# A change to a kernel

A Trainium2 kernel in raw Bass. Each change is traced through the code before it is run; then its result is given, and at the end why.

## The kernel

This version passes the check below. Parts that the changes do not touch are left out, as marked.

~~~python
import math
from contextlib import ExitStack
import concourse.bass as bass
from concourse import mybir
F32 = mybir.dt.float32
F16 = mybir.dt.float16
I32 = mybir.dt.int32
U32 = mybir.dt.uint32
ALU = mybir.AluOpType
ACT = mybir.ActivationFunctionType
X_AXIS = mybir.AxisListType.X
P = 128
BANK = 512
LN_EPS = 1e-5
MASKED = -1000000000.0
def build(nc, x, ctxT, mask, WqT, bq, Wk, bk, Wv, bv, w_routerT, gate_up, down, w_gateT, w_upT, w_downT,
          fm_wT, fm_b, fc_wT, fc_b, centroidsT, expert_biases, Ws_up, Ws_down, W_up, W_down, out):
    TOK, D = x.shape
    NB, _, S2 = ctxT.shape
    NT = TOK // P
    TPB = NT // NB
    KC = D // P
    SL = S2 - P
    QS = float(D) ** -0.5
    E0, _, F2 = gate_up.shape
    F0 = F2 // 2
    FC0 = F0 // P
    E1, _, F1 = W_up.shape
    TOP1 = 8
    HD = fm_b.shape[0]
    NH = D // HD
    FD = 2 * HD
    HG = P // FD
    NG = NH // HG
    NX0 = 31
    COLS0 = 32
    NX1 = 192
    assert NX0 >= E0 - 1 + TOK // P and NX1 >= E1 - 1 + TOK * TOP1 // P
    RING = 8
    GROUPS0, GROUPS1 = COLS0 // RING, NX1 // RING
    scaled0 = nc.dram_tensor("scaled0", [TOK, D], F32).ap()
    routed0 = nc.dram_tensor("routed0", [NX0 * P, D], F32).ap()
    XW = D + 2 * E1
    PAY = 4
    SUMS = 8
    QROWS = P + TOK
    FAR = float(1 << 15)
    DUMPS = RING * P
    AHEAD = 16
    KEEP = 46
    HELD = 24
    queue1 = nc.dram_tensor("queue1", [E1 * QROWS, XW], F32).ap()
    routed1 = nc.dram_tensor("routed1", [DUMPS + TOK * TOP1, D], F32).ap()
    ctx = ExitStack()
    with ctx:
        def sb(name, shape, dt=F32):
            return ctx.enter_context(nc.sbuf_tensor(name, shape, dt))
        sems = {}
        STEPS = {}
        for shared, names in (
            ("attention0_psum", ("xn1T_ps", "s0_ps", "p0T_ps", "attn0_ps")),
            ("ffn0_psum", ("lg0_ps", "gate0_ps", "rank0_ps", "up0_ps", "ffn0_ps")),
            ("attention0_sbuf", ("xn1T", "p0", "p0T")),
            ("ffn0_sbuf", ("sg0", "th0")),
            ("softmax0_steps", ("s0", "nm0", "rinv0")),
            ("norm2_steps", ("x1", "stats2", "mv2", "var2", "xn2")),
            ("router0_steps", ("lg0", "best0", "best_i0", "top0", "sel0", "sgd0", "score0", "xs0")),
            ("hidden0_steps", ("ha0", "h0")),
            ("counts0_steps", ("rank0", "sel_sum0")),
            ("projection1_psum", ("invT_ps", "fc_ps", "xn4T_ps", "lg1_ps", "ffn1_ps", "rank1_ps")),
            ("query1_psum", ("xn3T_ps", "qf_ps")),
            ("norm3_steps", ("x2", "stats3", "mv3", "var3", "xn3", "x2b")),
            ("norm4_steps", ("x3", "stats4", "mv4", "var4", "xn4")),
            ("router1_steps", ("hs1", "biased", "best1", "rep1", "sel1", "sig_d1", "place1", "sig1")),
            ("weights1_steps", ("w_exp1", "w_sig", "w_sel", "w_sum")),
            ("shares1_steps", ("w_sume", "w_inv")),
            ("keys1_steps", ("key1", "sel_sum1", "slots1", "slot1")),
            ("places1_psum", ("count1_ps", "end1_ps", "expert1_ps", "row1_ps")),
            ("places1_steps", ("count1", "ntiles1", "tiles1", "start1", "began1", "active1", "origin1", "first1", "shift1",
                               "row1", "row_of1", "expert_of1")),
            ("gates1_steps", ("idx_y", "w_col")),
            ("route_psum", ("count_ps", "base_ps", "end_ps", "row_ps")),
            ("route_steps", ("count", "ntiles", "end", "key_all", "key", "slot_i", "hi_i", "hi", "lo_", "lo")),
        ):
            for i, name in enumerate(names):
                STEPS[name] = (shared, i + 1, len(names))
        def tiles0(k):
            return (NX0 - k + RING - 1) // RING
        def turns0(n):
            return RING - 1 if isinstance(n, int) and n == GROUPS0 - 1 else RING
        LATER = {}
        for k in range(RING):
            LATER[f"x1_in{k}"] = (f"rows_out{k}", 16 * tiles0(k))
        for i in range(4):
            LATER[f"sums_in{i}"] = (f"w0_in{i}", 32 * ((NX0 - i + 3) // 4))
# ... lines 96 to 99 left out
        for name, before in (("x1T_ps", "x0T_ps"), ("x1T", "x0T"), ("up1_ps", "eg0_ps"), ("w_now", "sg0x"), ("h1T", "e0T"),
                             ("dn1_ps", "dn0"), ("y1_1", "y0")):
            LATER[name] = (before, NX0)
        def S(name):
            name = STEPS[name][0] if name in STEPS else name
            name = LATER[name][0] if name in LATER else name
            if name not in sems:
                sems[name] = ctx.enter_context(nc.semaphore(name))
            return sems[name]
        def nth(name, n):
            if name in LATER:
                return n + LATER[name][1]
            if name not in STEPS:
                return n
            _, step, steps = STEPS[name]
            return n * steps + (step - steps)
        def some(n):
            return not (isinstance(n, int) and n <= 0)
        X = sb("X", [P, NT, D])
# ... lines 119 to 156 left out
        keys1 = sb("keys1", [P, E1])
        slots8 = sb("slots8", [P, TOP1])
        slot1 = sb("slot1", [P, NT * TOP1], I32)
        pos1 = sb("pos1", [1, NX1])
        expert_rep = sb("expert_rep", [E1, P])
# ... lines 162 to 185 left out
        R = sb("R", [P, E1 * KC * P + E1 * D])
        Q = sb("Q", [P, 11264])
        def carver(region, at=0):
            where = [at]
            def take(*dims):
                n = 1
                for d in dims:
                    n *= d
                v = region[:, where[0]:where[0] + n]
                where[0] += n
                if len(dims) == 2:
                    v = v.rearrange("p (a b) -> p a b", a=dims[0])
                if len(dims) == 3:
                    v = v.rearrange("p (a b c) -> p a b c", a=dims[0], b=dims[1])
                if len(dims) == 4:
                    v = v.rearrange("p (a b c d) -> p a b c d", a=dims[0], b=dims[1], c=dims[2])
                return v
            return take
        r = carver(R)
        WB = 4
        ffn_at = WB * (KC * F2 + FC0 * D) - (2 * KC * F0 + FC0 * D)
        expert_w = [(r(KC, F2), r(FC0, D)) for _ in range(WB)]
        r = carver(R, ffn_at)
        wg, wu, wd = r(KC, F0), r(KC, F0), r(FC0, D)
        wr = r(KC, E0)
        cT = r(NB, KC, S2)
        cL = r(NB, KC, SL * HG)
        wk, wq, wv = r(KC, D), r(KC, D), r(KC, D)
        bkc, bqc, bvb = r(KC), r(KC), r(D)
        kT = r(NB, KC, S2)
        qk = r(NB, KC, S2)
        bqk = r(NB, S2)
        v0 = r(NB, 2, D)
        msk = r(TPB, S2)
        xn1, xn1T, s0, p0, p0T = r(D), r(KC, P), r(S2), r(2, P), r(2, P)
        xn2, xn2T, xs0 = r(D), r(KC, P), r(D)
        th0, a0, h0 = r(F0), r(F0), r(FC0, P)
        g0, y0 = r(RING, D), r(RING, D)
        x0T, sg0, e0T = r(2, KC, P), r(2, F0), r(2, FC0, P)
        key0 = r(NT, E0)
        head_at = r(HG, SL)
        one_lo0 = r(4 * P // 2).bitcast(F16).rearrange("p (k n) -> p k n", k=4)
        one_hi0 = r(4 * COLS0 // 2).bitcast(F16).rearrange("p (k n) -> p k n", k=4)
        NUP = E1 * KC * F1
        w_up1 = R[:, 0:NUP].rearrange("p (e c f) -> p e c f", e=E1, c=KC)
        w_dn1 = R[:, NUP:NUP + E1 * D].rearrange("p (e d) -> p e d", e=E1)
        LATE = 24
        r = carver(R, NUP + (E1 - LATE) * D)
        prob = r(2, S2 * HG)
        probT, leftT = r(2, HG, P), r(2, P)
        ofT, oT, inv_wide = r(NG, P), r(NG, P), r(NH, FD)
        th1, hs1T = r(P), r(P)
        yg_even, xn3, xn3T, qf = r(D), r(D), r(KC, P), r(2, NG, P)
        q = carver(Q)
        kbd, vb, vl = q(NB, NH, S2), q(NB, NH, FD), q(NB, NH, FD)
        fcw, wsu, wsd, cen = q(NG, D), q(KC, F1), q(D), q(KC, E1)
        fcb, ebb = q(D), q(E1)
        fm2, fmr, fmc, fmk = q(2, P), q(P), q(1), q(1)
        xn4T = q(KC, P)
        pay = q(PAY, XW)
        q = carver(Q)
        g1, y1 = q(RING, XW), q(RING, D)
        x1T, w_now, h1T = q(2, KC, P), q(2, KC, F1), q(4, P)
        active1, began1, row_at = q(NX1), q(NX1), q(NX1)
        sums1 = R[:, 0:SUMS * TOP1 * D].rearrange("p (n k d) -> p n k d", n=SUMS, k=TOP1)
        PS = ctx.enter_context(nc.psum_tensor("PS", [P, 8, BANK], F32))
        def bank(b):
            return PS[:, b, :]
        x_t = x.rearrange("(t p) d -> p t d", p=P)
        out_t = out.rearrange("(t p) d -> t p d", p=P)
        block = ctx.enter_context(nc.Block())
        def chunks(a):
            return a.rearrange("(c p) n -> p c n", p=P)
        def tile_loop(eng, body):
            body(0)
            with eng.Fori(1, NT - 1, 1) as t:
                body(t)
            body(NT - 1)
        def group_loop(eng, groups, body):
            body(0)
            with eng.Fori(1, groups - 1, 1) as n:
                body(n)
            body(groups - 1)
        def xn4(t):
            return pay[:, t % PAY, 0:D]
        def yg(u):
            return yg_odd[:, :] if u % 2 else yg_even
        def row(ap, t):
            return ap[:, bass.ts(t, 1), :].rearrange("p a d -> p (a d)")
        @block.sync
        def _(sp):
            for b in range(NB):
                sp.dma_start(cT[:, b], chunks(ctxT[b])).then_inc(S("ctx_in"), 16)
            for dst, src in ((wk, Wk), (wq, WqT), (wv, Wv)):
                sp.dma_start(dst, chunks(src)).then_inc(S("ctx_in"), 16)
            sp.dma_start(bkc, bk).then_inc(S("ctx_in"), 16)
            sp.dma_start(bqc, bq).then_inc(S("ctx_in"), 16)
            sp.dma_start(bvb, bv.partition_broadcast(P)).then_inc(S("ctx_in"), 16)
# ... lines 284 to 296 left out
            queue1_pads = queue1.rearrange("(e r) d -> r e d", e=E1)[0:P]
            sp.wait_ge(S("pads_made"), 1)
            for t in range(NT):
                sp.wait_ge(S("xs0"), nth("xs0", t + 1))
                sp.dma_start(scaled0[t * P:(t + 1) * P, :], xs0).then_inc(S("xs0_stored"), 16)
                at = slice(t * E1 // NT, (t + 1) * E1 // NT)
                sp.dma_start(queue1_pads[:, at], pads[:, :].unsqueeze(1).broadcast_to([P, E1 // NT, XW])).then_inc(S("pads_in"), 16)
            sp.wait_ge(S("expert_row"), 1)
            def load0(n, k):
                j = n * RING + k
                if isinstance(n, int) and n == 0 and k in (2, 3):
                    sp.wait_ge(S(f"rows_in{k - 2}"), 16)
                if some(j - WB + 1):
                    sp.wait_ge(S("dn0"), j - WB + 1)
                e = sp.value_load(expert_of[0:1, bass.ts(j, 1)], min_val=0, max_val=E0 - 1)
                gu, dn = expert_w[k % WB]
                sp.dma_start(gu, gate_up[bass.ts(e, 1), :, :].rearrange("a (c p) f -> p (a c) f", p=P)).then_inc(S(f"w0_in{k % WB}"), 16)
                sp.dma_start(dn, down[bass.ts(e, 1), :, :].rearrange("a (c p) f -> p (a c) f", p=P)).then_inc(S(f"w0_in{k % WB}"), 16)
            def out0(n, k):
                sp.wait_ge(S("y0"), n * RING + k + 1)
                sp.dma_start(routed0[bass.ts(n * RING + k, P), :], y0[:, k]).then_inc(S(f"rows_out{k}"), 16)
            def experts0(n):
                for k in range(RING):
                    if k < turns0(n):
                        load0(n, k)
                    if k >= WB:
                        out0(n, k - WB)
                    elif not (isinstance(n, int) and n == 0):
                        out0(n - 1, k + RING - WB)
            group_loop(sp, GROUPS0, experts0)
            for k in range(RING - WB, turns0(GROUPS0 - 1)):
                out0(GROUPS0 - 1, k)
            sp.wait_ge(S("y0"), NX0)
            for k in range(RING):
                sp.wait_ge(S(f"rows_out{k}"), 16 * tiles0(k))
                sp.wait_ge(S(f"rows_in{k}"), 16 * GROUPS0)
            sp.wait_ge(S("setup1_done"), 1)
            EB = 8
            for i in range(2):
                sp.wait_ge(S(f"yg{i}"), 16)
            for e in range(0, E1, EB):
                for c in range(KC):
                    sp.dma_start(w_up1[:, e:e + EB, c], W_up[e:e + EB, c * P:(c + 1) * P].rearrange("e p f -> p e f")).then_inc(S("w1_in"), 16)
            for e in range(0, E1, EB):
                if e == E1 - LATE:
                    sp.wait_ge(S("attention1_done"), 1)
                sp.dma_start(w_dn1[:, e:e + EB], W_down[e:e + EB].rearrange("e f d -> f e d")).then_inc(S("w1_in"), 16)
            for i in range(PAY):
                sp.wait_ge(S(f"queued{i}"), 16 * TOP1 * (NT // PAY))
            sp.wait_ge(S("pads_in"), 16 * NT)
            sp.wait_ge(S("row_of1"), nth("row_of1", 1))
            for j in range(NX1):
                if j % RING == 0:
                    _, at = nc.values_load_multi_w_load_instructions(row_of[0:1, j:j + RING], engines=(sp.engine,), min_val=0, max_val=E1 * QROWS - P,
                                                                     skip_runtime_bounds_check_because="the row names whole tiles of the regions alone")
                k = j % RING
                if j >= RING:
                    sp.wait_ge(S("x1T_ps"), nth("x1T_ps", j - RING + 1))
                    sp.wait_ge(S("w_col"), nth("w_col", j - RING + 1))
                sp.dma_start(g1[:, k, :], queue1[bass.ds(at[k], P), :]).then_inc(S(f"x1_in{k}"), 16)
            for k in range(RING):
                sp.wait_ge(S(f"placed{k}"), nth(f"placed{k}", 16 * (NX1 // RING)))
            for t in range(NT):
                if t >= SUMS:
                    sp.wait_ge(S("final"), t - SUMS + 1)
                sp.dma_start(sums1[:, t % SUMS], routed1[DUMPS + t * P * TOP1:DUMPS + (t + 1) * P * TOP1, :].rearrange("(p k) d -> p k d", k=TOP1)).then_inc(S(f"sums_in{t % SUMS}"), 16)
            sp.wait_ge(S("out_stored"), 16 * NT)
        def route_totals(pe, E, L):
            pe.wait_ge(S("sel_total"), L + 1)
            pe.matmul(bank(0)[0:E, 0:1], sel_sum[:, 0:E], ones16[:, 0:1], start=True, stop=True).then_inc(S("count_ps"), 1)
        def route_bases(pe, E, L):
            pe.wait_ge(S("tiles"), 2 * (L + 1))
            pe.matmul(bank(1)[:, 0:E], tiles16[0:E, 1:1 + P], tri[0:E, 0:E], start=True, stop=True).then_inc(S("base_ps"), 1)
            pe.matmul(bank(2)[0:E, 0:1], triinc[0:E, 0:E], tiles16[0:E, 0:1], start=True, stop=True).then_inc(S("end_ps"), 1)
        def route_row(pe, E, NX, L):
            pe.wait_ge(S("ended"), L + 1)
            pe.matmul(bank(3)[0:1, 0:NX], ones16[0:E, 0:1], ended[0:E, 0:NX], start=True, stop=True).then_inc(S("row_ps"), 1)
        def scalar_makes(k, L):
            return L == 1 and k % 2 == 1
        def route_vector(dve, key, one_lo, one_hi, E, NX, per, L):
            n = NT * per
            dve.wait_ge(S("count_ps"), nth("count_ps", L + 1))
            dve.tensor_copy(tiles_of[0:E, 0:1], bank(0)[0:E, 0:1]).then_inc(S("count"), 1)
            dve.wait_ge(S("count"), nth("count", L + 1))
            dve.tensor_scalar(small[0:E, 0:NT], step128[0:E, :], tiles_of[0:E, 0:1], 0.0, ALU.is_lt, ALU.add,
                              accum_out=tiles_of[0:E, 1:2]).then_inc(S("ntiles"), 1)
            dve.wait_ge(S("ntiles"), nth("ntiles", L + 1))
            dve.tensor_copy(tiles16[0:E, 0:1], tiles_of[0:E, 1:2]).then_inc(S("tiles"), 1)
            dve.tensor_scalar(tiles16[0:E, 1:1 + P], ones16[0:E, :], tiles_of[0:E, 1:2], None, ALU.mult).then_inc(S("tiles"), 1)
            dve.wait_ge(S("base_ps"), nth("base_ps", L + 1))
            dve.tensor_scalar(base[:, 0:E], bank(1)[:, 0:E], float(P), 1.0, ALU.mult, ALU.add).then_inc(S("base"), 1)
            dve.wait_ge(S("end_ps"), nth("end_ps", L + 1))
            dve.tensor_copy(tiles_of[0:E, 2:3], bank(2)[0:E, 0:1]).then_inc(S("end"), 1)
            dve.wait_ge(S("end"), nth("end", L + 1))
            dve.tensor_scalar(ended[0:E, 0:NX], iota16[0:E, 0:NX], tiles_of[0:E, 2:3], None, ALU.is_ge).then_inc(S("ended"), 1)
            dve.wait_ge(S("base"), L + 1)
            dve.tensor_tensor(key, rank[:, :, 0:E], base[:, 0:E].unsqueeze(1).broadcast_to([P, NT, E]), ALU.add).then_inc(S("key_all"), 1)
            dve.wait_ge(S("key_all"), nth("key_all", L + 1))
            dve.tensor_tensor(key, key, sel[:, :, 0:E], ALU.mult).then_inc(S("key"), 1)
            dve.wait_ge(S("key"), nth("key", L + 1))
            if per == 1:
# ... lines 398 to 428 left out
                def tile8(t):
                    pair4(2 * t, t)
                    pair4(2 * t + 1, t)
# ... lines 432 to 438 left out
        def _(pe):
# ... lines 440 to 499 left out
            def logits0(t):
                pe.wait_ge(S("xn2T"), t + 1)
                for c in range(KC):
                    i = pe.matmul(bank(4)[:, D:D + E0], xn2T[:, c, :], wr[:, c, :], start=(c == 0), stop=(c == KC - 1))
                i.then_inc(S("lg0_ps"), 1)
# ... lines 505 to 566 left out
            def key_features(b):
                for g in range(NG):
                    i = pe.matmul(bank(5 + g // 2)[:, (g % 2) * S2:(g % 2 + 1) * S2], fm2[:, g % 2, :], cT[:, b, g // 2, :], start=True, stop=True)
                i.then_inc(S("kf_ps"), 1)
            def value_features(b, g):
                pe.matmul(bank(7)[:, g * P:(g + 1) * P], cT[:, b, g // 2, 0:P], fm2[:, g % 2, :], start=True, stop=False)
                i = pe.matmul(bank(7)[:, g * P:(g + 1) * P], ones_row[:, :], fmr[0:1, :], start=False, stop=True)
                if g == NG - 1:
                    i.then_inc(S("vf_ps"), 1)
            def left_features(b, g):
                pe.matmul(bank(1)[0:SL * HG, g * P:(g + 1) * P], cL[:, b, g // 2, :], fm2[:, g % 2, :], start=True, stop=False)
                i = pe.matmul(bank(1)[0:SL * HG, g * P:(g + 1) * P], ones_row[:, 0:SL * HG], fmr[0:1, :], start=False, stop=True)
                if g == NG - 1:
                    i.then_inc(S("vl_ps"), 1)
            def pair4(i):
                for k in range(4):
                    pe.wait_ge(S("one_hi"), 4 * i + k + 1)
                    pe.matmul(bank(4)[:, 0:COLS0], one_lo0[:, k, :], one_hi0[:, k, 0:COLS0], start=(i == 0 and k == 0), stop=(i == NT // 4 - 1 and k == 3)).then_inc(S("pair"), 1)
            def keep_clock(n, b=3):
                for _ in range(n):
                    pe.matmul(bank(b)[:, 0:P], ident[:, :], ident[:, :], start=True, stop=True)
# ... lines 588 to 651 left out
            pe.wait_ge(S("vl"), 1)
            keep_clock(7)
            x0_T(0, 0)
            group_loop(pe, GROUPS0, experts0)
            expert_down0(GROUPS0 - 1, turns0(GROUPS0 - 1) - 1)
            keep_clock(3)
            pe.wait_ge(S("sg0x"), NX0)
            pe.wait_ge(S("x0T"), NX0)
            pe.wait_ge(S("y0"), NX0)
            for b in range(1, NB):
                key_features(b)
                for g in range(NG):
                    value_features(b, g)
                    keep_clock(1)
                for g in range(NG):
                    left_features(b, g)
                    keep_clock(1)
            pe.wait_ge(S("small1_in"), 16 * 6)
            def xn3_T(u):
                pe.wait_ge(S("xn3"), nth("xn3", u + 1))
                if u >= 2:
                    pe.wait_ge(S("leftT"), NG * (u - 1))
                elif u == 1:
                    pe.wait_ge(S("qf"), 1)
                for c in range(KC):
                    i = pe.transpose(bank(5)[:, c * P:(c + 1) * P], xn3[:, c * P:(c + 1) * P], ident[:, :])
                i.then_inc(S("xn3T_ps"), 1)
            def features(u):
                pe.wait_ge(S("xn3T"), u + 1)
                if u >= 1:
                    pe.wait_ge(S("leftT"), NG * (u - 1) + 1)
                for g in range(NG):
                    i = pe.matmul(bank(5)[:, g * P:(g + 1) * P], fm2[:, g % 2, :], xn3T[:, g // 2, :], start=True, stop=True)
                i.then_inc(S("qf_ps"), 1)
            def scores1(t, g):
                s = 2 * (g % 2)
                b = t // TPB
                pe.wait_ge(S("qf"), t + 1)
                if some(NG * t + g - 1):
                    pe.wait_ge(S("prob"), NG * t + g - 1)
                for h in (0, 2, 1, 3):
                    own = slice(P // 2 * (h // 2), P // 2 * (h // 2) + P // 2)
                    i = pe.matmul(bank(s + h // 2)[:, (h % 2) * S2:(h % 2 + 1) * S2], qf[own, t % 2, g, :], kbd[own, b, HG * g + h, :], start=True, stop=True)
                i.then_inc(S("s1_ps"), 1)
            def probs1_T(t, g):
# ... lines 697 to 706 left out
                if g == 0 and t + 1 < NT:
                    pe.wait_ge(S("xn3T"), t + 2)
                if g == 1 and t + 1 < NT:
                    pe.wait_ge(S("qf"), t + 2)
                pe.transpose(bank(5)[0:SL * HG, 0:P], prob[:, p, P * HG:S2 * HG], ident[:, :]).then_inc(S("leftT_ps"), 1)
            def attend1(t, g):
# ... lines 713 to 722 left out
                for h in range(HG):
                    i = pe.matmul(o[FD * h:FD * (h + 1), :], vb[:, b, HG * g + h, :], probT[:, p, h, :], start=False, stop=True, skip_group_check=True)
                i.then_inc(S("o_ps"), 1)
            def inv_T(t):
                pe.wait_ge(S("inv_wide"), t + 1)
# ... lines 728 to 733 left out
            def project(t):
                pe.wait_ge(S("of"), t + 1)
                for g in range(NG):
                    i = pe.matmul(bank(7)[:, 0:D], ofT[:, g, :], fcw[:, g, :], start=(g == 0), stop=(g == NG - 1))
                i.then_inc(S("fc_ps"), 1)
            def xn4_T(t):
                pe.wait_ge(S("xn4"), nth("xn4", t + 1))
                for c in range(KC):
                    i = pe.transpose(bank(7)[:, c * P:(c + 1) * P], xn4(t)[:, c * P:(c + 1) * P], ident[:, :])
                i.then_inc(S("xn4T_ps"), 1)
# ... lines 744 to 750 left out
            def shared1(t):
                pe.wait_ge(S("sel1"), nth("sel1", t + 1))
                pe.wait_ge(S("aff"), t + 1)
                pe.matmul(bank(7)[:, 0:D], hs1T, wsd, start=True, stop=True).then_inc(S("ffn1_ps"), 1)
            def ranks1(t):
                if some(t):
                    pe.wait_ge(S("sel_sum1"), nth("sel_sum1", t))
                pe.matmul(bank(7)[:, D:D + E1], tri[:, :], row(sel, t), start=True, stop=False)
                pe.matmul(bank(7)[:, D:D + E1], ones16[:, :], sel_sum[:, :], start=False, stop=False)
                pe.matmul(bank(7)[:, D:D + E1], key_l[:, :], key_r[:, :], start=False, stop=True).then_inc(S("rank1_ps"), 1)
# ... lines 761 to 785 left out
                if t >= 1:
                    logits1(t - 1)
                attend1(t, 3)
                if t + 2 < NT:
                    xn3_T(t + 2)
            pe.wait_ge(S("kbd"), NB * NG * HG)
            xn3_T(0)
            keep_clock(2)
            features(0)
            keep_clock(3)
            pe.wait_ge(S("vb"), NB)
            pe.wait_ge(S("vl"), NB)
            xn3_T(1)
            scores1(0, 0)
            scores1(0, 1)
            keep_clock(6, 7)
            pe.wait_ge(S("consts1"), 1)
            for t in range(NT):
                attention1(t)
            t = NT - 1
            keep_clock(5)
            shared1(t - 1)
            ranks1(t - 1)
            keep_clock(2)
            inv_T(t)
            keep_clock(4)
            project(t)
            keep_clock(12)
            xn4_T(t)
            keep_clock(2)
            logits1(t)
            keep_clock(8)
            shared1(t)
            ranks1(t)
            keep_clock(4)
            pe.wait_ge(S("sel_total"), 2)
            pe.matmul(bank(0)[0:E1, 0:1], sel_sum[:, 0:E1], ones16[:, 0:1], start=True, stop=True).then_inc(S("count1_ps"), 1)
            keep_clock(2)
            pe.wait_ge(S("tiles1"), nth("tiles1", 1))
            pe.matmul(bank(1)[0:E1, 0:1], triinc[0:E1, 0:E1], tiles16[0:E1, 0:1], start=True, stop=True).then_inc(S("end1_ps"), 1)
            keep_clock(3)
            pe.wait_ge(S("active1"), nth("active1", 1))
            pe.matmul(bank(2)[:, 0:NX1], expert_rep[:, :], active1[0:E1, :], start=True, stop=True).then_inc(S("expert1_ps"), 1)
            pe.wait_ge(S("shift1"), nth("shift1", 1))
            pe.matmul(bank(0)[0:1, 0:NX1], tiles_of[0:E1, 3:4], active1[0:E1, :], start=True, stop=True).then_inc(S("row1_ps"), 1)
            keep_clock(KEEP)
            def x1_T(j):
                k = j % RING
                pe.wait_ge(S(f"x1_in{k}"), nth(f"x1_in{k}", 16 * (j // RING + 1)))
                for c in range(KC):
                    i = pe.transpose(bank(j % 2)[:, c * P:(c + 1) * P], g1[:, k, c * P:(c + 1) * P], ident[:, :])
                i.then_inc(S("x1T_ps"), 1)
            def experts(at):
                _, e = nc.values_load_multi_w_load_instructions(expert_of[0:1, at:at + HELD], engines=(pe.engine,), min_val=0, max_val=E1 - 1,
                                                                skip_runtime_bounds_check_because="the row names experts alone")
                return list(e)
            def up1(j):
                p = j % 2
                pe.wait_ge(S("x1T"), nth("x1T", j + 1))
                pe.wait_ge(S("w_now"), nth("w_now", j + 1))
                if j >= 2:
                    pe.wait_ge(S("h1T"), nth("h1T", j - 1))
                for c in range(KC):
                    i = pe.matmul(bank(2 + p)[:, 0:P], w_now[:, p, c, :], x1T[:, p, c, :], start=(c == 0), stop=(c == KC - 1))
                i.then_inc(S("up1_ps"), 1)
            def down1(j, e):
                pe.wait_ge(S("h1T"), nth("h1T", j + 1))
                if j >= 2:
                    pe.wait_ge(S(f"y1_{j % 2}"), nth(f"y1_{j % 2}", j // 2))
                pe.matmul(bank(6 + j % 2)[:, 0:D], h1T[:, j % 4, :], w_dn1[:, bass.ts(e, 1), :], start=True, stop=True).then_inc(S("dn1_ps"), 1)
            pe.wait_ge(S("w1_in"), 16 * (E1 // 8) * (KC + 1))
            pe.wait_ge(S("expert_of1"), nth("expert_of1", 1))
            e = experts(0)
            x1_T(0)
            x1_T(1)
            for j in range(NX1 + 2):
                if j % HELD == HELD - 1 and j + 1 < NX1:
                    e += experts(j + 1)
                if j < NX1:
                    up1(j)
                if j + 2 < NX1:
                    x1_T(j + 2)
                if j >= 2:
                    down1(j - 2, e[j - 2])
        @block.scalar
        def _(act):
            for i in range(4):
                n = NT // 4
                if i == 1:
                    act.wait_ge(S("x_in"), 16)
                    act.wait_ge(S("ctx_in"), 16 * (NB + 6))
                act.dma_start(X[:, n * i:n * i + n, :], x_t[:, n * i:n * i + n, :]).then_inc(S("x_in"), 16)
            for b in range(NB):
                for m in range(KC):
                    act.wait_ge(S("qk_ps"), KC * b + m + 1)
                    act.activation(qk[:, b, m, :], bank(4 + 2 * b + m)[:, 0:S2], ACT.Copy, scale=QS).then_inc(S("qk"), 1)
            for b in range(NB):
                act.wait_ge(S("bqk_ps"), b + 1)
                act.activation(bqk[0:1, b, :], bank(b)[0:1, 0:S2], ACT.Copy, scale=QS).then_inc(S("bqk"), 1)
            def xn1_T(u):
                act.wait_ge(S("xn1T_ps"), nth("xn1T_ps", u + 1))
                if some(u):
                    act.wait_ge(S("s0_ps"), nth("s0_ps", u))
                act.activation(xn1T.rearrange("p c n -> p (c n)"), bank(0)[:, 0:D], ACT.Copy).then_inc(S("xn1T"), 1)
            def probs0(u):
                act.wait_ge(S("nm0"), nth("nm0", u + 1))
                if some(u):
                    act.wait_ge(S("p0T_ps"), nth("p0T_ps", u))
                if some(u):
                    act.wait_ge(S("rinv0"), nth("rinv0", u))
                act.activation(p0.rearrange("p c n -> p (c n)")[:, 0:S2], s0, ACT.Exp, bias=nm0[:, :], accum_out=rsum[:, :]).then_inc(S("p0"), 1)
            def probs0_T(u):
                act.wait_ge(S("p0T_ps"), nth("p0T_ps", u + 1))
                if some(u):
                    act.wait_ge(S("attn0_ps"), nth("attn0_ps", u))
                act.activation(p0T.rearrange("p c n -> p (c n)"), bank(2)[:, 0:2 * P], ACT.Copy).then_inc(S("p0T"), 1)
            def xn2_T(u):
                act.wait_ge(S("xn2T_ps"), nth("xn2T_ps", u + 1))
                if some(u):
                    act.wait_ge(S("up0_ps"), nth("up0_ps", u))
                act.activation(xn2T.rearrange("p c n -> p (c n)"), bank(4)[:, 0:D], ACT.Copy).then_inc(S("xn2T"), 1)
            def score0(t):
                act.wait_ge(S("best0"), nth("best0", t + 1))
                if some(t):
                    act.wait_ge(S("score0"), nth("score0", t))
                act.activation(sg_e[:, 0:1], best[:, 0:1], ACT.Exp, scale=-1.0).then_inc(S("sg0"), 1)
            def gate0(t):
                act.wait_ge(S("gate0_ps"), nth("gate0_ps", t + 1))
                if some(t):
                    act.wait_ge(S("ha0"), nth("ha0", t))
                act.activation(th0, bank(5), ACT.Tanh, scale=0.5).then_inc(S("th0"), 1)
# ... lines 917 to 951 left out
            def value_exps(b):
                act.wait_ge(S("vf_ps"), b + 1)
                act.activation(vb[:, b, :, 0:FD], bank(7).rearrange("p (h f) -> p h f", h=NH), ACT.Exp).then_inc(S("vb"), 1)
            def left_exps(b):
                act.wait_ge(S("vl_ps"), b + 1)
                act.activation(vl[0:SL * HG, b, :, 0:FD], bank(1)[0:SL * HG, :].rearrange("p (h f) -> p h f", h=NH), ACT.Exp).then_inc(S("vl"), 1)
# ... lines 958 to 960 left out
            def x0_T(n, k):
                j = n * RING + k
                act.wait_ge(S("x0T_ps"), j + 1)
                if some(j - 1):
                    act.wait_ge(S("eu0_ps"), j - 1)
                act.activation(x0T[:, k % 2].rearrange("p c n -> p (c n)"), bank(4 + k % 2)[:, 0:D], ACT.Copy).then_inc(S("x0T"), 1)
            def silu0(n, k):
                j = n * RING + k
                act.wait_ge(S("eg0_ps"), j + 1)
                if some(j - 1):
                    act.wait_ge(S("e0T"), j - 1)
                act.activation(sg0[:, k % 2], bank(k % 2), ACT.Silu).then_inc(S("sg0x"), 1)
# ... lines 973 to 981 left out
            def xn3_T(u):
                act.wait_ge(S("xn3T_ps"), nth("xn3T_ps", u + 1))
                if u:
                    act.wait_ge(S("qf_ps"), nth("qf_ps", u))
                act.activation(xn3T.rearrange("p c n -> p (c n)"), bank(5)[:, 0:D], ACT.Copy).then_inc(S("xn3T"), 1)
            def features(u):
                act.wait_ge(S("qf_ps"), nth("qf_ps", u + 1))
                if u >= 2:
                    act.wait_ge(S("s1_ps"), NG * (u - 1))
                act.activation(qf[:, u % 2].rearrange("p g n -> p (g n)"), bank(5), ACT.Exp, bias=fmc).then_inc(S("qf"), 1)
            def probs1(t, g):
                act.wait_ge(S("nmax"), NG * t + g + 1)
# ... lines 994 to 999 left out
            def probs1_T(t, g):
                act.wait_ge(S("leftT_ps"), NG * t + g + 1)
                if some(NG * t + g - 1):
                    act.wait_ge(S("o_ps"), NG * t + g - 1)
                act.activation(leftT[0:SL * HG, g % 2], bank(5)[0:SL * HG, 0:P], ACT.Copy).then_inc(S("leftT"), 1)
            def xn4_T(t):
                act.wait_ge(S("xn4T_ps"), nth("xn4T_ps", t + 1))
                act.activation(xn4T.rearrange("p c n -> p (c n)"), bank(7)[:, 0:D], ACT.Copy).then_inc(S("xn4T"), 1)
            def oT_out(t):
                act.wait_ge(S("o_ps"), NG * (t + 1))
                if t:
                    act.wait_ge(S("of"), t)
                act.activation(oT.rearrange("p g n -> p (g n)"), bank(6), ACT.Copy).then_inc(S("oT"), 1)
            def logits1(t):
                act.wait_ge(S("lg1_ps"), nth("lg1_ps", t + 1))
                if some(t):
                    act.wait_ge(S("hs1"), nth("hs1", t))
                act.activation(th1, bank(7)[:, E1:E1 + P], ACT.Tanh, scale=0.5).then_inc(S("th1"), 1)
                act.activation(row(weight, t), bank(7)[:, 0:E1], ACT.Exp, scale=-1.0).then_inc(S("aff"), 1)
# ... lines 1019 to 1052 left out
            def x1_T(j):
                act.wait_ge(S("x1T_ps"), nth("x1T_ps", j + 1))
                act.activation(x1T[:, j % 2].rearrange("p c n -> p (c n)"), bank(j % 2)[:, 0:D], ACT.Copy).then_inc(S("x1T"), 1)
            def silu1(j):
                act.wait_ge(S("up1_ps"), nth("up1_ps", j + 1))
                if j >= 4:
                    act.wait_ge(S("dn1_ps"), nth("dn1_ps", j - 3))
                act.activation(h1T[:, j % 4, :], bank(2 + j % 2)[:, 0:P], ACT.Silu).then_inc(S("h1T"), 1)
# ... lines 1061 to 1080 left out
        def _(dve):
# ... lines 1082 to 1107 left out
            def norm1(u):
                if some(u):
                    dve.wait_ge(S("xn1T_ps"), nth("xn1T_ps", u))
                dve.tensor_scalar(xn1, row(X, u), row(mv_all, u)[:, 0:1], rstd_all[:, bass.ts(u, 1)], ALU.subtract, ALU.mult).then_inc(S("xn1"), 1)
# ... lines 1112 to 1134 left out
            def norm_apply(t, name, dst):
                dve.wait_ge(S("rstd" + name), t + 1)
                dve.tensor_scalar(dst, row(X, t), mv[:, 0:1], rstd[:, :], ALU.subtract, ALU.mult).then_inc(S("xn" + name), 1)
            def norm2(u):
                if some(u):
                    dve.wait_ge(S("xn2T_ps"), u)
                norm_apply(u, "2", xn2)
# ... lines 1142 to 1166 left out
            def ranks0(t):
                dve.wait_ge(S("rank0_ps"), nth("rank0_ps", t + 1))
                dve.tensor_copy(row(rank, t)[:, 0:E0], bank(7)[:, 0:E0]).then_inc(S("rank0"), 1)
                dve.tensor_tensor(sel_sum[:, 0:E0], sel_sum[:, 0:E0], row(sel, t)[:, 0:E0], ALU.add).then_inc(S("sel_sum0"), 1)
            def gated0(t):
                dve.wait_ge(S("th0"), nth("th0", t + 1))
                dve.scalar_tensor_tensor(a0, th0, 1.0, bank(5), ALU.add, ALU.mult).then_inc(S("ha0"), 1)
            def hidden0(t):
                dve.wait_ge(S("ha0"), nth("ha0", t + 1))
                dve.wait_ge(S("up0_ps"), nth("up0_ps", t + 1))
                if some(t):
                    dve.wait_ge(S("ffn0_ps"), nth("ffn0_ps", t))
                dve.scalar_tensor_tensor(h0.rearrange("p c n -> p (c n)"), a0, 0.5, bank(6), ALU.mult, ALU.mult).then_inc(S("h0"), 1)
            def shared0(t):
                dve.wait_ge(S("ffn0_ps"), nth("ffn0_ps", t + 1))
                dve.tensor_tensor(row(X, t), row(X, t), bank(7)[:, 0:D], ALU.add).then_inc(S("x1s"), 1)
# ... lines 1183 to 1235 left out
            def own_left(b):
                dve.wait_ge(S("vl"), b + 1)
                dve.wait_ge(S("head_of"), 1)
                for h in range(HG):
                    own = vl[0:SL * HG, b, :, :].rearrange("p (g h) v -> p g h v", h=HG)[:, :, h, :]
                    dve.tensor_scalar(own, own, head_of[0:SL * HG, h:h + 1], None, ALU.mult).then_inc(S("vl_own"), 1)
# ... lines 1242 to 1250 left out
            def out_x0(n, k):
                j = n * RING + k
                dve.wait_ge(S("dn0"), j + 1)
                if some(16 * n):
                    dve.wait_ge(S(f"rows_out{k}"), 16 * n)
                dve.tensor_copy(y0[:, k], bank(6 + k % 2)[:, 0:D]).then_inc(S("y0"), 1)
# ... lines 1257 to 1265 left out
            def residual2(u):
                dve.wait_ge(S(f"yg{u % 2}"), 16 * (u // 2 + 1))
                dve.tensor_tensor(row(X, u), row(X, u), yg(u), ALU.add).then_inc(S("x2"), 1)
                dve.wait_ge(S("x2"), nth("x2", u + 1))
                dve.sem_inc(S("waited_dve"), 1)
                norm_stats(u, "3")
            def norm3(u):
                if some(u):
                    dve.wait_ge(S("xn3T_ps"), nth("xn3T_ps", u))
                norm_apply(u, "3", xn3)
                dve.wait_ge(S("xn3"), nth("xn3", u + 1))
                dve.tensor_tensor(row(X, u), row(X, u), fcb, ALU.add).then_inc(S("x2b"), 1)
            def softmax1(t, g):
                dve.wait_ge(S("s1_ps"), NG * t + g + 1)
                if some(NG * t + g - 1):
                    dve.wait_ge(S("prob"), NG * t + g - 1)
                src = PS[:, 2 * (g % 2):2 * (g % 2) + 2, 0:2 * S2].rearrange("p b (h k) -> p b h k", h=2)
                dve.tensor_reduce(nmax2[:, g % 2, :].rearrange("p (b h) -> p b h", b=2), src, X_AXIS, ALU.max, negate=True).then_inc(S("nmax"), 1)
            def probs1_T(t, g):
                dve.wait_ge(S("probT_ps"), NG * t + g + 1)
                if some(NG * t + g - 1):
                    dve.wait_ge(S("o_ps"), NG * t + g - 1)
                dve.tensor_copy(probT[:, g % 2].rearrange("p h n -> p (h n)"), bank(4)).then_inc(S("probT"), 1)
            def inverse(t):
                dve.wait_ge(S("prob"), NG * (t + 1))
                if t:
                    dve.wait_ge(S("inv_wide"), t)
                dve.reciprocal(inv[:, :], den[:, t % 2, :]).then_inc(S("inv"), 1)
# ... lines 1294 to 1311 left out
            def norm4(t):
                if t >= PAY:
                    dve.wait_ge(S(f"queued{t % PAY}"), 16 * TOP1 * (t // PAY))
                dve.wait_ge(S("rstd4"), t + 1)
                dve.tensor_scalar(xn4(t), row(X, t), mv4[:, 0:1], rstd4[:, :], ALU.subtract, ALU.mult).then_inc(S("xn4"), 1)
            def router1(t):
# ... lines 1318 to 1333 left out
                dve.tensor_tensor(row(sel, t), small[:, :], lg2[:, :], ALU.not_equal).then_inc(S("sel1"), 1)
                s = t % PAY
                dve.tensor_scalar(pay[:, s, D:D + E1], row(weight, t), 1.0, None, ALU.add).then_inc(S("sig_d1"), 1)
                dve.wait_ge(S("sel1"), nth("sel1", t + 1))
# ... lines 1338 to 1346 left out
            def slots_of(t):
                dve.tensor_tensor(sel_sum[:, :], sel_sum[:, :], row(sel, t), ALU.add).then_inc(S("sel_sum1"), 1)
                dve.wait_ge(S("key1"), nth("key1", t + 1))
                dve.max(slots8[:, :], keys1[:, :]).then_inc(S("slots1"), 1)
                dve.wait_ge(S("slots1"), nth("slots1", t + 1))
                dve.tensor_scalar(slot1[:, t * TOP1:(t + 1) * TOP1], slots8[:, :], -1.0, None, ALU.add).then_inc(S("slot1"), 1)
            def attention1(t):
                probs1_T(t, 0)
# ... lines 1355 to 1409 left out
            def step(name):
                dve.wait_ge(S(name), nth(name, 1))
# ... lines 1412 to 1426 left out
            dve.scalar_tensor_tensor(first, bank(1)[0:E1, 0:1], -float(P), origin, ALU.mult, ALU.add).then_inc(S("first1"), 1)
            step("first1")
            dve.tensor_scalar(shift, first, FAR + P, None, ALU.add).then_inc(S("shift1"), 1)
            step("row1_ps")
            dve.tensor_tensor(row_at[0:1, :], bank(0)[0:1, 0:NX1], pos1[:, :], ALU.add).then_inc(S("row1"), 1)
            step("row1")
            dve.tensor_scalar(row_of[:, :], row_at[0:1, :], 0.0, None, ALU.max).then_inc(S("row_of1"), 1)
            dve.tensor_copy(expert_of[:, :], bank(2)[0:1, 0:NX1]).then_inc(S("expert_of1"), 1)
            step("expert_of1")
            def weight_sum(t):
                dve.tensor_scalar(row(weight, t), row(weight, t), 1.0, None, ALU.add).then_inc(S("w_exp1"), 1)
                dve.wait_ge(S("w_exp1"), nth("w_exp1", t + 1))
                dve.reciprocal(row(weight, t), row(weight, t)).then_inc(S("w_sig"), 1)
                dve.wait_ge(S("w_sig"), nth("w_sig", t + 1))
                dve.tensor_tensor(row(weight, t), row(weight, t), row(sel, t), ALU.mult).then_inc(S("w_sel"), 1)
                dve.wait_ge(S("w_sel"), nth("w_sel", t + 1))
                dve.tensor_reduce(rstd_all[:, t:t + 1], row(weight, t), X_AXIS, ALU.add).then_inc(S("w_sum"), 1)
            def shares():
                dve.wait_ge(S("w_sum"), nth("w_sum", NT))
                dve.tensor_scalar(rstd_all[:, :], rstd_all[:, :], 1e-8, None, ALU.add).then_inc(S("w_sume"), 1)
                dve.wait_ge(S("w_sume"), nth("w_sume", 1))
                dve.reciprocal(rstd_all[:, :], rstd_all[:, :]).then_inc(S("w_inv"), 1)
            def places(j, e):
                k, a = j % RING, j % AHEAD
                dve.wait_ge(S(f"x1_in{k}"), nth(f"x1_in{k}", 16 * (j // RING + 1)))
                if j >= AHEAD:
                    dve.wait_ge(S(f"placed{k}"), nth(f"placed{k}", 16 * (j // RING - 1)))
                dve.tensor_scalar(idx_y[:, a:a + 1], g1[:, k, bass.ds(e + (D + E1), 1)].bitcast(I32), dump_at[:, k:k + 1], None, ALU.max).then_inc(S("idx_y"), 1)
                dve.tensor_copy(w_col[:, a:a + 1], g1[:, k, bass.ds(e + D, 1)]).then_inc(S("w_col"), 1)
            def weights_up(j, e):
                if j >= 2:
                    dve.wait_ge(S("up1_ps"), nth("up1_ps", j - 1))
                dve.tensor_copy(w_now[:, j % 2].rearrange("p c f -> p (c f)"),
                                w_up1[:, bass.ts(e, 1)].rearrange("p o c f -> p (o c f)")).then_inc(S("w_now"), 1)
            def out_x1(j):
                k = j % RING
                dve.wait_ge(S("dn1_ps"), nth("dn1_ps", j + 1))
                if j >= RING:
                    dve.wait_ge(S(f"placed{k}"), nth(f"placed{k}", 16 * (j // RING)))
                dve.wait_ge(S("w_col"), nth("w_col", j + 1))
                dve.tensor_scalar(y1[:, k], bank(6 + j % 2)[:, 0:D], w_col[:, j % AHEAD:j % AHEAD + 1], None, ALU.mult).then_inc(S("y1_1"), 1)
            def experts(at):
                _, e = nc.values_load_multi_w_load_instructions(expert_of[0:1, at:at + HELD], engines=(dve.engine,), min_val=0, max_val=E1 - 1,
                                                                skip_runtime_bounds_check_because="the row names experts alone")
                return list(e)
            dve.wait_ge(S("w1_in"), 16 * (E1 // 8) * (KC + 1))
            e = experts(0)
            weights_up(0, e[0])
            for j in range(NX1 + 3):
                if j < NX1:
                    places(j, e[j % HELD])
                    if j % HELD == HELD - 1 and j + 1 < NX1:
                        e = experts(j + 1)
                if j + 1 < NX1:
                    weights_up(j + 1, e[(j + 1) % HELD])
                if j >= 3 and j % 2 == 0:
                    out_x1(j - 3)
                if j % 10 == 9 and j // 10 < NT:
                    weight_sum(j // 10)
            shares()
            dve.wait_ge(S("w_inv"), nth("w_inv", 1))
            for t in range(NT):
                dve.wait_ge(S(f"sums_in{t % SUMS}"), nth(f"sums_in{t % SUMS}", 16 * (t // SUMS + 1)))
                part = sums1[:, t % SUMS]
                for i, k in enumerate((TOP1 // 2, TOP1 // 4, TOP1 // 8)):
                    dve.tensor_tensor(part[:, 0:k], part[:, 0:k], part[:, k:2 * k], ALU.add).then_inc(S("summed"), 1)
                    dve.wait_ge(S("summed"), 3 * t + i + 1)
                dve.scalar_tensor_tensor(X[:, t, :], part[:, 0], rstd_all[:, t:t + 1], X[:, t, :], ALU.mult, ALU.add).then_inc(S("final"), 1)
        @block.gpsimd
        def _(pool):
            pool.memset(ident[:, :], 0.0).then_inc(S("pool_const"), 1)
            pool.memset(tri[:, :], 0.0).then_inc(S("pool_const"), 1)
            pool.memset(triinc[:, :], 0.0).then_inc(S("pool_const"), 1)
            pool.memset(head_at, 0.0).then_inc(S("pool_const"), 1)
            pool.wait_ge(S("pool_const"), 4)
            pool.affine_select(out=head_at, in_=head_at, compare_op=ALU.not_equal, fill=1.0, base=0, pattern=[[-1, HG], [-HG, SL]], channel_multiplier=1).then_inc(S("pool_const"), 1)
            pool.affine_select(out=ident[:, :], in_=ident[:, :], compare_op=ALU.not_equal, fill=1.0, base=0, pattern=[[-1, P]], channel_multiplier=1).then_inc(S("pool_const"), 1)
            pool.affine_select(out=tri[:, :], in_=tri[:, :], compare_op=ALU.is_ge, fill=1.0, base=0, pattern=[[-1, P]], channel_multiplier=1).then_inc(S("pool_const"), 1)
            pool.affine_select(out=triinc[:, :], in_=triinc[:, :], compare_op=ALU.is_gt, fill=1.0, base=0, pattern=[[-1, P]], channel_multiplier=1).then_inc(S("pool_const"), 1)
            pool.iota(iota16[:, :], pattern=[[1, NX1]], base=0, channel_multiplier=0, allow_small_or_imprecise_dtypes=True).then_inc(S("pool_const"), 1)
            pool.iota(step128[:, :], pattern=[[P, NT]], base=0, channel_multiplier=0, allow_small_or_imprecise_dtypes=True).then_inc(S("pool_const"), 1)
            pool.iota(token_id[:, :], pattern=[[P, NT]], base=0, channel_multiplier=1, allow_small_or_imprecise_dtypes=True).then_inc(S("pool_const"), 1)
            pool.wait_ge(S("pool_const"), 11)
            pool.sem_inc(S("consts"), 1)
            pool.memset(key_l[:, :], float(P + 1)).then_inc(S("keys_const"), 1)
            pool.memset(key_r[:, :], 1.0).then_inc(S("keys_const"), 1)
            pool.iota(pos1[:, :], pattern=[[P, NX1]], base=-int(FAR), channel_multiplier=0, allow_small_or_imprecise_dtypes=True).then_inc(S("pool_const1"), 1)
            pool.iota(dump_at[:, :], pattern=[[P, RING]], base=0, channel_multiplier=1, allow_small_or_imprecise_dtypes=True).then_inc(S("pool_const1"), 1)
            pool.iota(place0[:, :], pattern=[[P * TOP1, NT]], base=DUMPS - 1, channel_multiplier=TOP1, allow_small_or_imprecise_dtypes=True).then_inc(S("pool_const1"), 1)
            pool.iota(expert_rep[:, :], pattern=[[0, P]], base=0, channel_multiplier=1, allow_small_or_imprecise_dtypes=True).then_inc(S("pool_const1"), 1)
            pool.iota(region0[:, :], pattern=[[0, 1]], base=0, channel_multiplier=QROWS, allow_small_or_imprecise_dtypes=True).then_inc(S("pool_const1"), 1)
            pool.wait_ge(S("keys_const"), 2)
# ... lines 1519 to 1526 left out
            def power1(i):
                part = slice(NT // 4 * i, NT // 4 * (i + 1))
                pool.wait_ge(S("var1"), i + 1)
                pool.tensor_tensor(out=rstd_all[:, part], in0=rstd_all[:, part], in1=neg_half[:, part], op=ALU.pow).then_inc(S("rstd1"), 1)
            def power(name, t):
                pool.wait_ge(S("var" + name), nth("var" + name, t + 1))
                pool.tensor_tensor(out=rstd[:, :], in0=var_eps[:, :], in1=neg_half[:, 0:1], op=ALU.pow).then_inc(S("rstd" + name), 1)
            def power4(t):
                pool.wait_ge(S("var4"), nth("var4", t + 1))
                pool.tensor_tensor(out=rstd4[:, :], in0=var4[:, :], in1=neg_half[:, 0:1], op=ALU.pow).then_inc(S("rstd4"), 1)
# ... lines 1537 to 1564 left out
            def gather_y0(u):
                if u >= 2:
                    pool.wait_ge(S("x2"), nth("x2", u - 1))
                pool.indirect_dma_start(out=yg(u), out_offset=None, in_=routed0, in_offset=bass.IndirectOffsetOnAxis(ap=slot_i[:, u:u + 1], axis=0)).then_inc(S(f"yg{u % 2}"), 16)
            def queue_rows(t, at, count):
                pool.wait_ge(S("slot1"), nth("slot1", t + 1))
                pool.wait_ge(S("sig1"), nth("sig1", t + 1))
                for k in range(at, at + count):
                    pool.indirect_dma_start(out=queue1, out_offset=bass.IndirectOffsetOnAxis(ap=slot1[:, t * TOP1 + k:t * TOP1 + k + 1], axis=0),
                                            in_=pay[:, t % PAY, :], in_offset=None).then_inc(S(f"queued{t % PAY}"), 16)
            gather_y0(0)
            gather_y0(1)
# ... lines 1577 to 1580 left out
            def widen(t):
                pool.wait_ge(S("inv"), t + 1)
                if t:
                    pool.wait_ge(S("invT_ps"), nth("invT_ps", t))
                pool.tensor_copy(inv_wide, inv[:, :].unsqueeze(2).broadcast_to([P, NH, FD])).then_inc(S("inv_wide"), 1)
            def in_step(t, g):
                if t < NT:
                    pool.wait_ge(S("nmax"), NG * t + g + 1)
# ... lines 1589 to 1612 left out
_OUT = ((2, 1024, 256), "float32")
# ... lines 1614 to 1633 left out
def kernel(**inputs):
# ... lines 1635 to 1638 left out
    for name, a in _layout(inputs).items():
        arrays[f"in_{name}"] = a
        args[name] = nc.dram_tensor(f"in_{name}", a.shape, mybir.dt.from_np(a.dtype), kind="ExternalInput").ap()
    result = nc.dram_tensor("out_x", [_OUT[0][0] * _OUT[0][1], _OUT[0][2]], F32, kind="ExternalOutput").ap()
# ... lines 1643 to 1646 left out
~~~

## The check

Each version is built for the chip and then run in the instruction-level simulator with its race detector on. The run must end, and the outputs must be finite and agree with the reference within bounds. A version can fail by a data race, a semaphore race, a deadlock, NaN or inf, wrong values, a read of memory that it has not written, or a refusal by the build. The simulator fills memory that was never written with NaN and refuses most reads of bytes that still belong to an earlier tile. The race detector takes semaphore waits and drains, with what follows from them, as order. Queue order serves between TensorE's matmuls and transposes, except in the row-tile case below; on another engine it does not order a compute instruction's write after an earlier compute instruction's read, whatever the distance. It also counts as data races, when nothing orders them, two engines on one PSUM bank and 32-partition quadrant, reads included; two matmuls from different row tiles of one tiling mode into one bank and quadrant; and two Pool instructions in which different Q7 cores both read or both write the same 16 partitions, the cores being counted from each operand's start partition. A wait on an engine's compute instruction covers its earlier compute instructions. Most reads of SBUF or PSUM bytes last written under another tensor's name are refused, padding included.

## Change 1, to the kernel above

~~~diff
--- before.py
+++ after.py
@@ -47,7 +47,6 @@
     FAR = float(1 << 15)
     DUMPS = RING * P
     AHEAD = 16
-    KEEP = 46
     HELD = 24
     queue1 = nc.dram_tensor("queue1", [E1 * QROWS, XW], F32).ap()
     routed1 = nc.dram_tensor("routed1", [DUMPS + TOK * TOP1, D], F32).ap()
@@ -233,9 +232,9 @@
         r = carver(R, NUP + (E1 - LATE) * D)
         prob = r(2, S2 * HG)
         probT, leftT = r(2, HG, P), r(2, P)
+        yg_even, xn3, xn3T, qf = r(D), r(D), r(KC, P), r(2, NG, P)
         ofT, oT, inv_wide = r(NG, P), r(NG, P), r(NH, FD)
         th1, hs1T = r(P), r(P)
-        yg_even, xn3, xn3T, qf = r(D), r(D), r(KC, P), r(2, NG, P)
         q = carver(Q)
         kbd, vb, vl = q(NB, NH, S2), q(NB, NH, FD), q(NB, NH, FD)
         fcw, wsu, wsd, cen = q(NG, D), q(KC, F1), q(D), q(KC, E1)
@@ -339,16 +338,19 @@
                     sp.dma_start(w_up1[:, e:e + EB, c], W_up[e:e + EB, c * P:(c + 1) * P].rearrange("e p f -> p e f")).then_inc(S("w1_in"), 16)
             for e in range(0, E1, EB):
                 if e == E1 - LATE:
+                    sp.wait_ge(S("o_ps"), NG * NT)
+                if e == E1 - EB:
                     sp.wait_ge(S("attention1_done"), 1)
                 sp.dma_start(w_dn1[:, e:e + EB], W_down[e:e + EB].rearrange("e f d -> f e d")).then_inc(S("w1_in"), 16)
-            for i in range(PAY):
-                sp.wait_ge(S(f"queued{i}"), 16 * TOP1 * (NT // PAY))
-            sp.wait_ge(S("pads_in"), 16 * NT)
             sp.wait_ge(S("row_of1"), nth("row_of1", 1))
             for j in range(NX1):
                 if j % RING == 0:
                     _, at = nc.values_load_multi_w_load_instructions(row_of[0:1, j:j + RING], engines=(sp.engine,), min_val=0, max_val=E1 * QROWS - P,
                                                                      skip_runtime_bounds_check_because="the row names whole tiles of the regions alone")
+                if j == 0:
+                    for i in range(PAY):
+                        sp.wait_ge(S(f"queued{i}"), 16 * TOP1 * (NT // PAY))
+                    sp.wait_ge(S("pads_in"), 16 * NT)
                 k = j % RING
                 if j >= RING:
                     sp.wait_ge(S("x1T_ps"), nth("x1T_ps", j - RING + 1))
@@ -828,7 +830,6 @@
             pe.matmul(bank(2)[:, 0:NX1], expert_rep[:, :], active1[0:E1, :], start=True, stop=True).then_inc(S("expert1_ps"), 1)
             pe.wait_ge(S("shift1"), nth("shift1", 1))
             pe.matmul(bank(0)[0:1, 0:NX1], tiles_of[0:E1, 3:4], active1[0:E1, :], start=True, stop=True).then_inc(S("row1_ps"), 1)
-            keep_clock(KEEP)
             def x1_T(j):
                 k = j % RING
                 pe.wait_ge(S(f"x1_in{k}"), nth(f"x1_in{k}", 16 * (j // RING + 1)))
@@ -853,11 +854,14 @@
                 if j >= 2:
                     pe.wait_ge(S(f"y1_{j % 2}"), nth(f"y1_{j % 2}", j // 2))
                 pe.matmul(bank(6 + j % 2)[:, 0:D], h1T[:, j % 4, :], w_dn1[:, bass.ts(e, 1), :], start=True, stop=True).then_inc(S("dn1_ps"), 1)
-            pe.wait_ge(S("w1_in"), 16 * (E1 // 8) * (KC + 1))
             pe.wait_ge(S("expert_of1"), nth("expert_of1", 1))
             e = experts(0)
+            keep_clock(6)
+            pe.wait_ge(S(f"queued{PAY - 1}"), 16 * TOP1 * (NT // PAY))
+            keep_clock(5)
             x1_T(0)
             x1_T(1)
+            pe.wait_ge(S("w1_in"), 16 * (E1 // 8) * (KC + 1))
             for j in range(NX1 + 2):
                 if j % HELD == HELD - 1 and j + 1 < NX1:
                     e += experts(j + 1)
@@ -1469,8 +1473,8 @@
                 _, e = nc.values_load_multi_w_load_instructions(expert_of[0:1, at:at + HELD], engines=(dve.engine,), min_val=0, max_val=E1 - 1,
                                                                 skip_runtime_bounds_check_because="the row names experts alone")
                 return list(e)
+            e = experts(0)
             dve.wait_ge(S("w1_in"), 16 * (E1 // 8) * (KC + 1))
-            e = experts(0)
             weights_up(0, e[0])
             for j in range(NX1 + 3):
                 if j < NX1:
~~~

### Trace

1. The diff, in order.
 - `KEEP = 46` goes.
 - In the late part of R, `yg_even, xn3, xn3T, qf` move ahead of `ofT, oT, inv_wide, th1, hs1T`.
 - SP: the `W_down` load at e = 40 now waits for `o_ps` ≥ NG*NT. The `attention1_done` wait moves to e = 56.
 - SP: the `queued{i}` and `pads_in` waits move behind the `row_of1` wait and the first register load.
 - PE: `keep_clock(KEEP)` goes. `keep_clock(6)`, a wait on `queued3` and `keep_clock(5)` come in, all on bank 3. The `w1_in` wait moves behind `x1_T(0)` and `x1_T(1)`.
 - DVE: `experts(0)` moves before its `w1_in` wait.

2. Shapes. The output gives TOK = 2048, D = 256, so NT = 16 and KC = 2. `NX1 = 192` against E1 - 1 + 128 fits E1 = 64 (191). `bank(5)` filled by NG*P gives NG = 4, and `for h in (0, 2, 1, 3)` gives HG = 4, so FD = 32 and NH = 16. w_up1 takes 64*2*128 = 16384 floats. The late region starts at 16384 + 40*256 = 26624 and holds 6144. S2 is not printed, but S2 = P + SL ≥ 128. Q must hold 32*S2 + 6210 floats in 11264, so S2 ≤ 157.

3. New offsets inside the late region: prob 0..8*S2, probT +1024, leftT +256, yg_even +256, xn3 +256, xn3T +256, qf +1024. ofT therefore starts at 8*S2 + 3072, then oT, inv_wide, th1 and hs1T follow. The sum is 8*S2 + 4864, at most 6120 for S2 = 157. The reordering does not change it, so nothing leaves R.

4. Do the e = 40 and e = 48 loads touch anything alive after `o_ps` = 64? They write late offsets 0..4096. ofT starts at 4096 or above for every S2 ≥ 128, so oT, inv_wide, th1 and hs1T, all used in the tail, lie in the last block. The e = 56 load covers 4096..6144 and keeps the `attention1_done` wait. The split lands on the right side.

5. Is everything in 0..4096 finished at 64? `i.then_inc(S("o_ps"), 1)` comes once per (t, g), so 64 belongs to t = 15, g = 3. At that point:
 - prob, probT and leftT are consumed by TensorE: the transposes and `vb`/`vl` matmuls precede the last increment, and matmuls complete in order. Their writers on ACT and DVE were waited for by PE.
 - qf's last reader is `scores1(15, 3)`, which must precede its own attend. xn3's and xn3T's last uses are `xn3_T(15)` and `features(15)`, also earlier.
 - yg_even is last read by `residual2(14)` on DVE. That precedes `norm3(14)`, whose `xn3` count PE waited for, and the gather into it was waited for by DVE.
 The printed `den` reader waits on `prob`; the writer of `den` is in left-out probs1. All printed readers of these bytes are covered.

6. Does `o_ps` carry another name's increments? It is in no STEPS group, and every use is raw, as in `act.wait_ge(S("o_ps"), NG * (t + 1))`. Only attend1 is seen to increment it. Lines 96 to 99 could map a later name onto it, but such increments would come after 64 and cannot satisfy the wait early.

7. Moving yg_even down changes what it overlaps from the ffn0 phase. Take S2 = 154 (SL = 26) as an example, with F0 = 512, FC0 = 4, E0 = 16. The carve at `ffn_at` begins at 9216. It reaches wr at 12288, cT 12320, msk's end 18944, y0's end 26522, x0T 27034, sg0 28058, e0T 29082, key0 29338, head_at 29442, one_lo0 29698 and one_hi0 29762. New yg_even is 26624 + 2512 = 29136..29392, over key0 and head_at. xn3 is 29392..29648, over head_at and one_lo0. xn3T is 29648..29904, over one_lo0 and one_hi0. In the old layout yg_even lay at 30928, past all of these. So a new overlap exists.

8. Is the first gather into yg_even ordered after readers of key0? `gather_y0(0)` reads routed0 and slot_i. The rows of routed0 are written by DMAs issued after `sp.wait_ge(S("y0"), n * RING + k + 1)`, so a gather ordered after those stores follows all DVE work up to y0, including route_vector. It also follows PE up to `dn0`, including every pair4. The waits of the gather itself are in left-out lines, but without them routed0 would already race. key0 and one_lo0/one_hi0 are closed by that chain. xn3 is written by DVE after yg arrives, and xn3T by ACT after PE's transpose.

9. head_at: is it read before the gather? Pool writes it at the start; DVE's own_left waits `S("head_of")` and reads the separate tile `head_of`. The instruction that turns head_at into head_of is left out, as is own_left's place in DVE's order. Nothing printed puts that read after y0, and its source is ready with `pool_const`. This stays the least visible point, not a shown fault.

10. SP's moved waits. For j = 0 the order is `row_of1`, register load of row_of[0:8], then the `queued` waits at 16*8*4 = 512 each, `pads_in` at 256, then the g1 DMA. The load reads row_of, written by DVE and waited for. No read of queue1 comes before the waits. Each queued count is that semaphore's full total for the queue phase, so no partial-sum ambiguity arises.

11. PE. The new `queued3` wait at 512 needs `queue_rows(15)`, which needs sig1 and slot1 from DVE, slot1 fed by `ranks1(15)`. That matmul was issued long before, so no cycle forms. If left-out lines map placed3 onto queued3, its increments need y1, hence down1, after this wait; the value 512 cannot come from them.

12. keep_clock on bank 3: the end phase uses banks 0, 1 and 2, and softmax reads of bank 3 ended before the last o_ps. Bank 3 is next used by up1(1), also TensorE from the same full tile, where queue order serves.

13. Early `x1_T(0)` and `x1_T(1)` write banks 0 and 1. DVE read bank 0 for `row1` and bank 1 for `first1`, both before `row_of1`; SP waited for `row_of1` before issuing x1_in0. That closes bank 0 and bank 1. up1(0) writes bank 2, read by the `expert_of1` copy, for which PE still waits first.

14. What else did the old `w1_in` wait give PE and ACT? It implied `attention1_done`. ACT now may write x1T in Q sooner. But x1_in0 is issued by SP after its own `attention1_done` wait, so the same order follows. w_up1 and w_dn1 are first read by DVE's weights_up and PE's down1, both behind 16*8*3 = 384. The number of DMAs is still 24, so the count is reachable.

15. DVE's `experts(0)` follows `step("expert_of1")`; expert_of is not rewritten, and only register reads moved. The next access, `weights_up(0, e[0])`, is still behind `w1_in`. Legal and ordered.

16. Weighing. No deadlock, bank conflict or stale read was found. The riskiest new access is the W_down load for experts 40 to 55 over prob to qf; it closes by `sp.wait_ge(S("o_ps"), NG * NT)` with ofT at 8*S2 + 3072 ≥ 4096. The residual doubt is the left-out reader of head_at under yg_even. The forecast is a pass.

Verdict before the run: it passes the check (chance of passing: 87 in 100).

### Result

The version passed the check. It also gave the right result on a Trainium2 chip.

## Why change 1 passed

A near version failed with a semaphore race:

~~~text
SemaphoreRace: PE (I-5946) waits for semaphore $143 queued3 >= 448, which can be met by Pool (I-21412) (incremented it to 400), Pool (I-21415) (incremented it to 416), Pool (I-21420) (incremented it to 432), Pool (I-21423) (incremented it to 448) and also by Pool (I-21428) (incremented it to 464), Pool (I-21431) (incremented it to 480), Pool (I-21436) (incremented it to 496), Pool (I-21439) (incremented it to 512): on hardware the wait may pass after either.
~~~

From that version to this one:

~~~diff
--- before.py
+++ after.py
@@ -857,10 +857,6 @@
             pe.wait_ge(S("expert_of1"), nth("expert_of1", 1))
             e = experts(0)
-            last = PAY - 1
-            pe.wait_ge(S(f"queued{last}"), 16 * (TOP1 * (NT // PAY) - 4))
-            keep_clock(10)
-            pe.wait_ge(S(f"queued{last}"), 16 * (TOP1 * (NT // PAY) - 1))
-            keep_clock(4)
-            pe.wait_ge(S(f"queued{last}"), 16 * TOP1 * (NT // PAY))
+            keep_clock(6)
+            pe.wait_ge(S(f"queued{PAY - 1}"), 16 * TOP1 * (NT // PAY))
             keep_clock(5)
             x1_T(0)
~~~

The place most easily broken is the new PE wait on a semaphore that DMAs in flight share. `queued3` receives 16 from each scatter in `queue_rows`: `TOP1 * (NT // PAY)` = 32 scatters, total 512. `norm4` waits for each earlier round's full count, so 384 is settled before tile 15. Its eight scatters then raise the count from 384 to 512, and the printed loop in `queue_rows` has no wait on `queued3` between them.

The near version waited at `16 * (TOP1 * (NT // PAY) - 4)` = 448. The message names I-21412 to I-21423 (400 to 448) as meeting it, and also I-21428 to I-21439 (464 to 512). The differing lines remove that wait and the one at 496, which the message does not name. They keep `pe.wait_ge(S(f"queued{PAY - 1}"), 16 * TOP1 * (NT // PAY))`: 512 needs every increment, so no choice of scatters is left.

The message gives the deciding rule. The Trainium skill's DMA page supports it: DMAs sharing a semaphore can fill one another's count, and only the full total means landed data. The early waits gated only `keep_clock`, so wrong output from them is unlikely (not run on a chip).

The W_down loads stay safe through `o_ps` ≥ 64 and, for the last block, `attention1_done`.

The trace in hindsight. The forecast was right. Step 10 decided it by noting that 512 is the full total of the queue phase, hence no partial sum. Step 11 applied the same value to PE and showed that the wait can be reached. Step 16 ranked the W_down load as the riskiest access; the near run points to the `queued3` wait instead.



Steps 8 and 9 rested on left-out lines: the gather's own waits and the reader of `head_at` under `yg_even`. Steps 6 and 11 left possible LATER entries open. The simulator pass settles these for the checker, and the chip run shows a right result there without proving the order.

To carry over. When a wait is added on a semaphore that several unordered DMAs increment, compare its value with the full total of all increments that can be in flight; a smaller value is a semaphore race when an increment that it does not count is ordered neither after the wait nor after the increments that it counts, even if it guards only clock-keeping matmuls.
